# A change to a kernel

A Trainium2 kernel in raw Bass. Each change is traced through the code before it is run; then its result is given, and at the end why.

## The inputs

The reference program's inputs, by name, type and shape:

~~~text
x: float32 [4096, 128]
adj: float32 [4096, 4096]
L0_gnn_W1: float32 [128, 128]
L0_gnn_b1: float32 [128]
L0_gnn_W2: float32 [128, 128]
L0_gnn_b2: float32 [128]
L1_gnn_ff0_w: float32 [2, 128, 128]
L1_gnn_ff1_w: float32 [2, 128, 128]
L1_gnn_attn_w: float32 [2, 256]
L1_gnn_g1: float32 [128]
L1_gnn_b1: float32 [128]
L1_gnn_g2: float32 [128]
L1_gnn_b2: float32 [128]
~~~

## The kernel

This version passes the check below. Parts that the changes do not touch are left out, as marked.

~~~python
import math
from contextlib import ExitStack
import concourse.bass as bass
from concourse import mybir
F32 = mybir.dt.float32
BF16 = mybir.dt.bfloat16
U8 = mybir.dt.uint8
I32 = mybir.dt.int32
ALU = mybir.AluOpType
ACT = mybir.ActivationFunctionType
AX_X = mybir.AxisListType.X
P = 128
GW = 512
BPG = GW // P
WIDE = 1024
JB = 2
RING = 4
# ... lines 18 to 23 left out
        self.turn, self.step, self.start = turn, step, start
# ... lines 25 to 30 left out
def at_turn(count):
    if isinstance(count, Count):
        assert count.start >= 0, count.start
        return count.turn * count.step + count.start
    return count
def bcast(column, n):
    return column.unsqueeze(2).broadcast_to([column.shape[0], column.shape[1], n])
def build(nc, t, out):
    N, C = t["adj"].shape[0], t["W1"].shape[0]
    K = (t["weights"].shape[1] - C - 6) // (3 * C + 2)
    B = N // P
    NG = N // GW
    NI = B // RING
    SN = 2
    HB = 3
    G = N // WIDE
    GB = WIDE // P
# ... lines 48 to 53 stand in the diff
    ctx = ExitStack()
    with ctx:
        block_scope = ctx
        def sb(name, shape, dtype, scope=None):
            return (scope or block_scope).enter_context(nc.sbuf_tensor(name, shape, dtype))
        def sem(name):
            return block_scope.enter_context(nc.semaphore(name))
        W = sb("W", [P, 4, B, C], F32)
        weights = sb("weights", [P, t["weights"].shape[1] + 1], F32)
        KC = K * C
        w2 = weights[:, 0:C]
        ff0, ff0T, ff1T = (weights[:, C + m * KC:C + (m + 1) * KC].rearrange("p (k c) -> p k c", c=C) for m in range(3))
        attnT = weights[:, C + 3 * KC:C + 3 * KC + 2 * K].rearrange("p (k s) -> p k s", s=2)
        vec = weights[:, C + 3 * KC + 2 * K:C + 3 * KC + 2 * K + 7]
        b1_col, b2_col = vec[:, 4:5], vec[:, 5:6]
        Z0, X1, Z1, ACC = range(4)
        ident = sb("ident", [P, P], F32)
        ident_u8 = sb("ident_u8", [P, P], U8)
# ... lines 72 to 101 left out
        Rrow = sb("Rrow", [P, 2, WIDE], F32)
# ... lines 103 to 121 left out
        sumsq = sb("sumsq", [P, GB], F32)
        rs = sb("rs", [P, GB], F32)
        fin_bn = sb("fin_bn", [P, GB, 6], F32)
        fin_mv = sb("fin_mv", [P, GB, 2], F32)
        fin_scale = sb("fin_scale", [P, GB], F32)
        fin_shift = sb("fin_shift", [P, GB], F32)
        tail_bn = sb("tail_bn", [P, GB, 6], F32)
        tail_mv = sb("tail_mv", [P, GB, 2], F32)
        tail_scale = sb("tail_scale", [P, GB], F32)
        tail_shift = sb("tail_shift", [P, BPG], F32)
        exp_shift = sb("exp_shift", [P, 1], F32)
        x1 = W[:, X1, :, :]
        xT0 = W[:, Z0, :, :].rearrange("p b c -> p (b c)")
        colacc = xT0
        raw_sums = xT0
        dinv_row = W[:, X1, :, :].rearrange("p b c -> p (b c)")
        rowbuf = W[:, Z1:ACC + 1, :, :].rearrange("p u b c -> p u (b c)")
# ... lines 139 to 155 stand in the diff
        Yw = sb("Yw", [P, B, C], F32)
        A = sb("A", [P, B, 2 * C + 1], F32)
        numS = sb("numS", [P, WIDE], F32)
        mix = sb("mix", [P, GB, 2, C], F32)
        squares = sb("squares", [P, GB, C], F32)
        final = sb("final", [P, GB, C], F32)
        ps = ctx.enter_context(nc.psum_tensor("ps", [P, 8, GW], F32))
        def sems(names):
            return [sem(name) for name in names.split()]
# ... lines 165 to 170 stand in the diff
        col_loaded = [sem(f"col_loaded{s}") for s in range(RING)]
        mask_stored = sems("mask_stored0 mask_stored1")
        mask_loaded = [sem(f"mask_loaded{s}") for s in range(TS)]
        xw_done, xw_ready, rowsum_done, deg_step, deg_ready, root_ready = sems(
            "xw_done xw_ready rowsum_done deg_step deg_ready root_ready")
        stat_ready, diag_ready, dinv_ready, pe_block, agg_done, h_summed, hT_ready, hw_done, g_ready, g_copied, mask_made, tile_step = sems(
            "stat_ready diag_ready dinv_ready pe_block agg_done h_summed hT_ready hw_done g_ready g_copied mask_made tile_step")
        own_ready, colown_done, colacc_done, colrow_ready, colpart_step = sems(
            "own_ready colown_done colacc_done colrow_ready colpart_step")
        weights_done, weights_read, gain_mix_ready, mix_step, products_ready, consts_ready, centred = sems(
            "weights_done weights_read gain_mix_ready mix_step products_ready consts_ready centred")
        raw_ready, tr_done, rows_ready, stats_ready, moments_ready, scale_ready, r2_ready, pool_step = sems(
            "raw_ready tr_done rows_ready stats_ready moments_ready scale_ready r2_ready pool_step")
        x1_ready, st_done, st_step, st_ready, s_turned, s_copied, s_stored = sems(
            "x1_ready st_done st_step st_ready s_turned s_copied s_stored")
        first_capped, first_row, first_relu, first_masked, half_relu, half_masked, early_step, early_ready, early_turned, early_copied, early_stored = sems(
            "first_capped first_row first_relu first_masked half_relu half_masked early_step early_ready early_turned early_copied early_stored")
        span_turned, top_step, top_done = sems("span_turned top_step top_done")
        mix_turned, mixT_ready, mix_done, mix_ready, z_done, z_read = sems(
            "mix_turned mixT_ready mix_done mix_ready z_done z_read")
        span_step, span_ready, npass_step, npass_ready = sems("span_step span_ready npass_step npass_ready")
        gref_step, below_ready, inside_step, exp_ready, weigh_step, yw_ready = sems(
            "gref_step below_ready inside_step exp_ready weigh_step yw_ready")
        row_in, row_capped, row_ready, relu_made, t_made, chunk_done = sems(
            "row_in row_capped row_ready relu_made t_made chunk_done")
        ref_step, drop_ready, factor_ready, kept = sems("ref_step drop_ready factor_ready kept")
        num_copied, fold_done, fold_read, inv_ready, att_made, squared, rs_step, rs_ready = sems(
            "num_copied fold_done fold_read inv_ready att_made squared rs_step rs_ready")
        y_scaled, y_ready, exp_y_ready, part_summed, sum_ready = sems(
            "y_scaled y_ready exp_y_ready part_summed sum_ready")
        fin_stats, fin_moments, fin_step, fin_scaled, fin_shifted, out_ready, stored = sems(
            "fin_stats fin_moments fin_step fin_scaled fin_shifted out_ready stored")
        act_gate, dve_gate, pool_gate, sp_gate = sems("act_gate dve_gate pool_gate sp_gate")
        half_done, tail_mixed, tail_stats, tail_moments, tail_step, tail_scaled, tail_shifted, tail_written, tail_ready = sems(
# ... lines 205 to 210 stand in the diff
        def row_of(tensor, g):
            return tensor[:, bass.ds(g * GW, GW)]
        def bank(g):
            return ps[:, bass.ds(g, 1), :].rearrange("p o n -> p (o n)")
        def dram_block(tensor, b):
            return tensor[bass.ds(b, 1), :, :].rearrange("o p n -> (o p) n")
        def group(k):
            return slice(k * BPG, (k + 1) * BPG)
        def cols(k, n=P):
            return slice(k * n, (k + 1) * n)
        ROW_CREDIT, COL_CREDIT = 2, RING
        STORE_CREDIT = 16
        MASK_CREDIT = B + COL_CREDIT
        AHEAD = 2
        LATE = AHEAD + RING
        ROUNDS = NI - 3
# ... lines 227 to 236 stand in the diff
            return [range(h * NG // 2, (h + 1) * NG // 2), range((1 - h) * NG // 2, (2 - h) * NG // 2)]
        WEIGHTS_AT = B - RING
        ROWS_IN = [16 * (B // 2)] * 2
        MAX_PASSES = 1 << 12
        ZR = B // 2
        Z_FIRST, Z_BANKS, Z_WAITING = 4, 4, 8
        QUARTERS = [(j, part) for j in range(JB) for part in range(2)]
        HALVED = range(1, 3)
        PHASE = NC
        EARLY = 6
        def more_passes(eng):
            eng.wait_ge(npass_ready, 1)
            return eng.value_load(npass[0:1, 0:1], min_val=0, max_val=MAX_PASSES)
        def late(n):
            if n < AHEAD:
                return rowbuf[:, n, :], ROUNDS * RING + AHEAD + RING + n
            return colbuf[:, n - AHEAD, :], ROUNDS * RING + AHEAD + n - AHEAD
        def head_slice(tensor, h):
            return tensor[:, bass.ds(h, 1), :].rearrange("p o n -> p (o n)")
        def blocks_of(k, part=None):
            lo = k * GB + (0 if part is None else part * BPG)
            return slice(lo, lo + (GB if part is None else BPG))
        def half_of(part):
            return slice(part * BPG, (part + 1) * BPG)
        def mixed_half(part, which):
            return mix[:, half_of(part), bass.ds(which, 1), :].rearrange("p b o c -> p b (o c)")
        tail_rows = numS[:, :].rearrange("p (b c) -> p b c", c=C)
        SPLIT = NC - TS
        LOG_K = math.log(K)
        PIECES = [slice(0, BPG), slice(BPG, BPG + 2), slice(BPG + 2, GB)]
        TAIL_BANK = 0
        def plane(which, blocks):
            return W[:, bass.ds(which, 1), blocks, :].rearrange("p o b c -> p (o b) c")
        block = ctx.enter_context(nc.Block())
        @block.sync
# ... lines 272 to 277 stand in the diff
                for lo, hi in row_parts(b):
                    sp.dma_start(rowbuf[:, b % 2, lo:hi], adj_rows[b, :, lo:hi])\
                        .then_inc((row_loaded if hi == N else half_loaded)[b % 2], 16)
                sp.wait_ge(pe_block, b + 1)
                if b >= RING:
                    sp.wait_ge(colacc_done, b - RING + 1)
                for own, landed in zip(near(b), (near_loaded[u], col_loaded[u])):
                    sp.dma_start(colbuf[:, u, own], adj_cols[b, :, own]).then_inc(landed, 16)
                if b == WEIGHTS_AT:
                    sp.dma_start(weights[:, 0:t["weights"].shape[1]], t["weights"]).then_inc(consts, 16)
            sp.wait_ge(colacc_done, B - 2)
# ... lines 289 to 295 stand in the diff
                sp.wait_ge(mask_made, turn + (1 + MASK_CREDIT))
                sp.dma_start(colbuf[:, u, :], dram_block(adj_cols, b)).then_inc(col_loaded[u], 16)
            for u in range(RING):
                reload(u, AHEAD + u, u)
            for n in range(AHEAD):
                sp.wait_ge(pe_block, RING + n + (1 + MASK_CREDIT))
                sp.wait_ge(mask_made, RING + n + (1 + MASK_CREDIT))
                sp.dma_start(late(n)[0], dram_block(adj_cols, late(n)[1])).then_inc(row_loaded[n], 16)
            with sp.Fori(1, ROUNDS) as i:
                for u in range(RING):
                    reload(u, i * RING + (AHEAD + u), i * RING + (AHEAD + u))
            for u in range(RING):
                reload(u, ROUNDS * RING + AHEAD + u, ROUNDS * RING + AHEAD + u)
            def source_row(h, g):
                sp.dma_start(Rrow[:, g % 2, :], s_dram[bass.ds(h, 1), cols(g, WIDE)].rearrange("o n -> (o n)").partition_broadcast(P))\
                    .then_inc(row_in, 16)
            def store(f, k):
                sp.wait_ge(out_ready, at_turn(f + 1))
                sp.dma_start(out_v[:, blocks_of(k), :], final[:, :, :]).then_inc(stored, 16)
            def phase(q, g, next_h, f):
                for c in range(NC):
                    sp.wait_ge(t_made, at_turn(q * (G * NC) + (g * NC + c + 1)))
                    sp.dma_start(mring[:, c % TS, :, :],
                                 mask_dram[cols(c, JB), :, cols(g, WIDE)].rearrange("b p n -> p b n"))\
                        .then_inc(mask_loaded[c % TS], 16)
                    if c == 6:
                        if isinstance(q, int) and g == 0:
                            sp.wait_ge(s_stored, 16)
                        else:
                            sp.wait_ge(relu_made, at_turn(q * (G * NC) + g * NC))
# ... lines 326 to 328 left out
            for n in range(LATE):
                turn = B - LATE + n
                sp.wait_ge(mask_made, turn + (1 + MASK_CREDIT))
                sp.dma_start(dram_block(mask_dram, late(n)[1]), mtile[:, turn % SN, :]).then_inc(mask_stored[turn % SN], 16)
            sp.wait_ge(early_stored, 16)
            source_row(0, 0)
            sp.wait_ge(agg_done, 2 * NG)
            for s in range(SN):
                sp.wait_ge(mask_stored[s], 16 * (B // SN) + STORE_CREDIT)
            sp.sem_inc(stored, 16)
            n = None
            for g in range(G):
                if g == G - 1:
                    more = more_passes(sp)
                phase(0, g, 0 if g < G - 1 else (more == 0), None)
            with sp.Fori(0, more * 2 + 1) as turn:
# ... lines 345 to 349 left out
            for n, own in enumerate(PIECES):
                sp.wait_ge(*((tail_written, 1) if n == 0 else (tail_ready, n)))
                sp.dma_start(out_v[:, (G - 1) * GB + own.start:(G - 1) * GB + own.stop, :], tail_rows[:, own, :]).then_inc(stored, 16)
            sp.wait_ge(stored, at_turn((last_phase + 2) * 16))
            sp.sem_inc(sp_gate, 1)
        @block.gpsimd
        def _(pool):
            pool.memset(ident[:, :], 0.0).then_inc(ident_ready, 1)
            pool.memset(half[:, :], -0.5).then_inc(ident_ready, 1)
            pool.wait_ge(ident_ready, 2)
            pool.affine_select(out=ident[:, :], in_=ident[:, :], compare_op=ALU.not_equal, fill=1.0, base=0,
                               pattern=[[-1, P]], channel_multiplier=1).then_inc(ident_ready, 1)
            pool.wait_ge(ident_ready, 3)
            pool.tensor_copy(ident_u8[:, :], ident[:, :]).then_inc(ident_ready, 1)
            pool.memset(ones[:, :], 1.0).then_inc(consts_ready, 1)
            pool.memset(keeps[:, 0:1], 1.0).then_inc(consts_ready, 1)
            pool.memset(keeps[:, 1:2], 0.0).then_inc(consts_ready, 1)
            pool.memset(mixed[:, :, 2 * C:2 * C + 1], 1.0 / C).then_inc(consts_ready, 1)
            def spread_scale(b):
# ... lines 369 to 381 stand in the diff
            pool.partition_all_reduce(y_bias[:, :, :].rearrange("p k c -> p (k c)"),
                                      bff[:, :, :].rearrange("p k c -> p (k c)"), P, bass.bass_isa.ReduceOp.add)\
                .then_inc(consts_ready, 1)
            pool.wait_ge(products_ready, 3)
            pool.partition_all_reduce(wag_mean[:, :], wag[:, :], P, bass.bass_isa.ReduceOp.add).then_inc(consts_ready, 1)
            pool.partition_all_reduce(g_mean[:, :, :].rearrange("p k c -> p (k c)"),
                                      gff[:, :, :].rearrange("p k c -> p (k c)"), P, bass.bass_isa.ReduceOp.add)\
                .then_inc(consts_ready, 1)
            pool.wait_ge(consts, 16)
            pool.wait_ge(skip_loaded, 16)
            pool.wait_ge(dinv_ready, B)
            for k in range(NG):
                own = raw_sums[:, cols(k, GW)]
                pool.tensor_scalar(own, own, b2_col, None, ALU.add).then_inc(skip_step, 1)
                pool.wait_ge(skip_step, k + 1)
                pool.tensor_tensor(own, own, dinv_row[:, cols(k, GW)], ALU.mult).then_inc(skip_ready, 1)
            done = [0]
            def pstep(instruction):
                done[0] += 1
                instruction.then_inc(pool_step, 1)
                pool.wait_ge(pool_step, done[0])
# ... lines 403 to 414 left out
            for k in range(NG):
                scale_rows(k)
                scale_again(k)
            def row_scale(m, part):
# ... lines 419 to 424 left out
                pool.tensor_tensor(rs[:, half_of(part)], rs[:, half_of(part)], half[:, 0:BPG], ALU.pow).then_inc(rs_ready, 1)
# ... lines 426 to 459 left out
        def _(act):
# ... lines 461 to 465 left out
            for k in range(NG):
                act.wait_ge(xw_done, k + 1)
                act.activation(xw_g[:, group(k), :].rearrange("p b c -> p (b c)"), ps[:, k, :], ACT.Copy).then_inc(xw_ready, 1)
            for b in range(B):
                parts = row_parts(b)
                for part, (lo, hi) in enumerate(parts):
                    act.wait_ge((row_loaded if hi == N else half_loaded)[b % 2], 16 * (b // 2 + 1))
                    row = rowbuf[:, b % 2, lo:hi]
# ... lines 474 to 477 left out
            for k in range(NG):
                act.wait_ge(h_summed, k + 1)
                act.activation(hT[:, k % HB, :], hT[:, k % HB, :], ACT.Relu).then_inc(hT_ready, 1)
# ... lines 481 to 485 left out
            act.wait_ge(g_ready, NG)
            def supply(turn, u, b):
                act.wait_ge(pe_block, turn + (MASK_CREDIT - 1))
                act.activation(stat[:, u, :], block_of(xw_g, b), ACT.Copy).then_inc(g_copied, 1)
            def store_mask(turn, b, tile):
                act.wait_ge(mask_made, turn + (1 + MASK_CREDIT))
                act.dma_start(dram_block(mask_dram, b), mtile[:, tile, :]).then_inc(mask_stored[tile], 16)
# ... lines 493 to 535 left out
            def exp_row(ph, slot):
                act.wait_ge(row_capped, at_turn(ph + 1))
                act.activation(Rrow[:, slot, :], Rrow[:, slot, :], ACT.Exp, scale=1.0 - SLOPE).then_inc(row_ready, 1)
            def relus(q, g, c):
# ... lines 540 to 543 left out
                for j in range(JB):
                    last = act.activation(T[:, c % TS, j, :], Rrow[:, g % 2, :], ACT.Relu,
                                          scale=ratio[:, c * JB + j:c * JB + j + 1], bias=small[:, 8:9])
                last.then_inc(relu_made, 1)
            def exp_half_row(part):
                act.wait_ge(*((first_capped, 1) if part == 0 else (row_capped, 1)))
                own = Rrow[:, 0, cols(part, GW)]
                act.activation(own, own, ACT.Exp, scale=1.0 - SLOPE).then_inc(first_row if part == 0 else row_ready, 1)
            def relu_quarter(n):
                j, part = QUARTERS[n]
                act.wait_ge(first_row if part == 0 else row_ready, 1)
                act.activation(T[:, 0, j, cols(part, GW)], Rrow[:, 0, cols(part, GW)], ACT.Relu,
                               scale=ratio[:, j:j + 1], bias=small[:, 8:9])\
                    .then_inc(first_relu if n < len(QUARTERS) - 1 else relu_made, 1)
            def relu_halves(c):
                for j in range(JB):
                    act.activation(T[:, c % TS, j, :], Rrow[:, 0, :], ACT.Relu, scale=ratio[:, c * JB + j:c * JB + j + 1],
# ... lines 561 to 564 left out
            def copy_sums(m, k):
# ... lines 566 to 568 left out
                lo = (k % 2) * 2
                act.activation(numS[:, :], ps[:, lo:lo + 2, :].rearrange("p a n -> p (a n)"), ACT.Copy).then_inc(num_copied, 2)
            def copy_half(q, part):
# ... lines 572 to 578 left out
                act.activation(numS[:, cols(part, GW)], ps[:, (G - 1) % 2 * 2 + part, :], ACT.Copy).then_inc(num_copied, 1)
            def square(m, h, part):
# ... lines 581 to 583 left out
                for i in range(part * BPG, (part + 1) * BPG):
# ... lines 585 to 587 left out
            def scale_y(m, h, part):
# ... lines 589 to 591 left out
                for i in range(part * BPG, (part + 1) * BPG):
# ... lines 593 to 602 left out
            def final_rows(f, k, dst, part):
# ... lines 604 to 607 left out
                for i in range(part * BPG, (part + 1) * BPG):
# ... lines 609 to 612 left out
            def ending(s, m, h, k, finish, last_pass):
                if s == 4 and k == G - 1:
                    copy_half(last_pass, 1)
                elif s == 4:
# ... lines 617 to 683 left out
            tail_exp(2)
            final_rows(previous - 2, G - 2, ACC - 3, 1)
            act.wait_ge(tail_shifted, 1)
            for i in range(BPG):
                last = act.activation(tail_rows[:, i, :], W[:, Z0, (G - 1) * GB + i, :], ACT.Identity,
                                      scale=tail_scale[:, i:i + 1], bias=tail_shift[:, i:i + 1])
            last.then_inc(tail_written, 1)
        @block.vector
        def _(v):
            v.sem_inc(rowsum_done, ROW_CREDIT)
            v.sem_inc(mask_made, MASK_CREDIT)
            v.sem_inc(t_made, TS)
            v.memset(zeros[:, :], 0.0).then_inc(zeros_ready, 1)
            v.memset(small[:, 8:9], -1.0).then_inc(zeros_ready, 1)
            v.memset(small[:, 9:10], 1.0).then_inc(zeros_ready, 1)
            v.memset(exp_shift[:, :], 1.0 - LOG_K).then_inc(zeros_ready, 1)
# ... lines 700 to 735 stand in the diff
                    v.scalar_tensor_tensor(out=small[:, 0:1], in0=rowpart[:, b % 2, 0:1], scalar=colpart[:, :],
                                           in1=rowpart[:, b % 2, 1:2], op0=ALU.add, op1=ALU.add).then_inc(deg_step, 1)
                else:
                    v.tensor_scalar(small[:, 0:1], rowpart[:, b % 2, 0:1], colpart[:, :], None, ALU.add).then_inc(deg_step, 1)
                v.wait_ge(deg_step, b * DS + 1)
                v.tensor_scalar(small[:, 1:2], small[:, 0:1], TINY, None, ALU.max).then_inc(deg_ready, 1)
                v.tensor_scalar(small[:, 2:3], small[:, 0:1], 0.0, TINY, ALU.is_gt, ALU.add).then_inc(deg_step, 1)
                v.wait_ge(deg_step, b * DS + 2)
                v.wait_ge(root_ready, b + 1)
                d = d_all[:, b:b + 1]
                v.reciprocal(small[:, 4:5], small[:, 3:4]).then_inc(deg_step, 1)
                v.wait_ge(deg_step, b * DS + 3)
                v.scalar_tensor_tensor(out=small[:, 6:7], in0=small[:, 4:5], scalar=small[:, 1:2], in1=small[:, 4:5],
                                       op0=ALU.mult, op1=ALU.mult).then_inc(deg_step, 1)
                v.wait_ge(deg_step, b * DS + 4)
                v.tensor_scalar(small[:, 7:8], small[:, 6:7], -0.5, 1.5, ALU.mult, ALU.add).then_inc(deg_step, 1)
                v.wait_ge(deg_step, b * DS + 5)
                v.scalar_tensor_tensor(out=d, in0=small[:, 4:5], scalar=small[:, 7:8], in1=small[:, 2:3],
                                       op0=ALU.mult, op1=ALU.mult).then_inc(deg_step, 1)
# ... lines 755 to 762 stand in the diff
                v.wait_ge(deg_step, b * DS + 7)
                if b >= RING:
                    v.wait_ge(dinv_ready, b - RING + 1)
                v.tensor_scalar(diag[:, u, :], ident[:, :], dinv_all[:, b:b + 1], None, ALU.mult).then_inc(diag_ready, 1)
                if HB2 < b < B - 1:
                    add_rest(b)
            v.tensor_tensor(d2_all[:, :], d_all[:, :], d_all[:, :], ALU.mult).then_inc(mix_step, 1)
            v.wait_ge(consts, 16)
            v.scalar_tensor_tensor(out=eps_all[:, :], in0=dinv_all[:, :], scalar=LN_EPS, in1=dinv_all[:, :],
                                   op0=ALU.mult, op1=ALU.mult)
            v.tensor_tensor(vec[:, 6:7], vec[:, 1:2], vec[:, 0:1], ALU.subtract).then_inc(mix_step, 1)
            v.wait_ge(mix_step, 2)
            v.tensor_scalar(vec[:, 6:7], vec[:, 6:7], 1.0 / C, None, ALU.mult).then_inc(mix_step, 1)
            v.wait_ge(mix_step, 3)
            v.tensor_scalar(gain_mix[:, :], ident[:, :], vec[:, 0:1], vec[:, 6:7], ALU.mult, ALU.add).then_inc(gain_mix_ready, 1)
            def add_first_bias(k):
                v.wait_ge(agg_done, k + 1)
                v.wait_ge(dinv_ready, (k + 1) * BPG)
                if k >= HB:
                    v.wait_ge(hw_done, k - HB + 1)
                v.scalar_tensor_tensor(out=hT[:, k % HB, :], in0=dinv_row[:, cols(k, GW)], scalar=b1_col, in1=ps[:, k, :],
# ... lines 784 to 788 left out
            for k in range(NG + SN):
                if k < NG:
# ... lines 791 to 802 left out
            for head in range(K):
                at = (1 - head) * C
                v.tensor_reduce(row_mean[:, head:head + 1], mixed[:, head, at:at + C], AX_X, ALU.add).then_inc(mix_step, 1)
# ... lines 806 to 812 left out
            def add_self(block, b):
                own = block[:, bass.ds(b * P, P)]
                v.tensor_tensor(own, own, ident[:, :], ALU.add).then_inc(own_ready, 1)
            def make_mask(turn, block, b, tile, stored):
                v.wait_ge(mask_stored[tile], stored)
                v.tensor_scalar(mtile[:, tile, :], block, 0.0, None, ALU.is_gt).then_inc(tile_step, 1)
                v.wait_ge(tile_step, turn + 1)
                own = mtile[:, tile, bass.ds(b * P, P)]
                v.tensor_tensor(own, own, ident_u8[:, :], ALU.max).then_inc(mask_made, 1)
            for turn, (u, b) in enumerate(FIRST_TURNS):
# ... lines 823 to 826 left out
                make_mask(turn, (rowbuf if turn >= RING else colbuf)[:, u, :], b, turn % SN, 16 * (turn // SN + 1))
# ... lines 828 to 832 left out
            with v.Fori(0, ROUNDS) as i:
                for u in range(RING):
                    v.wait_ge(col_loaded[u], i * 16 + 16 * (NI + 1))
                    add_self(colbuf[:, u, :], i * RING + (AHEAD + u))
                    v.wait_ge(own_ready, i * RING + (AHEAD + u + 1))
                    make_mask(i * RING + (len(FIRST_TURNS) + u), colbuf[:, u, :], i * RING + (AHEAD + u), u % SN,
# ... lines 839 to 851 left out
            def add_features(k):
                v.wait_ge(agg_done, NG + k + 1)
                v.wait_ge(skip_ready, k + 1)
                own = raw_sums[:, cols(k, GW)]
                v.tensor_tensor(own, ps[:, k, :], own, ALU.add).then_inc(raw_ready, 1)
            def stats(k):
                v.wait_ge(tr_done, k + 1)
                for ib in range(BPG):
                    last = v.bn_stats(bn[:, k * BPG + ib, :], ps[:, k, cols(ib)])
                last.then_inc(stats_ready, 1)
            def moments(k):
                v.wait_ge(stats_ready, k + 1)
                for b in range(k * BPG, (k + 1) * BPG):
                    last = v.bn_aggr(mv[:, b, :], bn[:, b, :])
                last.then_inc(moments_ready, 1)
            def normalise(k):
                v.wait_ge(scale_ready, k + 1)
                for b in range(k * BPG, (k + 1) * BPG):
                    last = v.tensor_scalar(x1[:, b, :], ps[:, k, cols(b % BPG)], mv[:, b, 0:1], rstd[:, b:b + 1],
# ... lines 871 to 874 left out
            for k in range(NG - 1):
# ... lines 876 to 892 left out
            stats(NG - 1)
            moments(NG - 1)
            normalise(NG - 2)
            normalise(NG - 1)
            v.wait_ge(st_done, NG)
            v.wait_ge(scale_ready, NG)
# ... lines 899 to 901 left out
            v.wait_ge(r2_ready, NG)
# ... lines 903 to 907 left out
            v.tensor_reduce(span[:, 0:K], st[:, K:2 * K, :], AX_X, ALU.max).then_inc(span_step, 1)
            v.tensor_reduce(span[:, K:2 * K], st[:, K:2 * K, :], AX_X, ALU.min).then_inc(span_step, 1)
# ... lines 910 to 924 left out
            def cap_row(ph, slot):
                v.wait_ge(row_in, at_turn(ph * 16 + 16))
                v.tensor_scalar(Rrow[:, slot, :], Rrow[:, slot, :], gref[:, CUR:CUR + 1], WINDOW, ALU.add, ALU.min)\
                    .then_inc(row_capped, 1)
            def cap_half_row(part):
                v.wait_ge(row_in, 16)
                own = Rrow[:, 0, cols(part, GW)]
                v.tensor_scalar(own, own, gref[:, CUR:CUR + 1], WINDOW, ALU.add, ALU.min)\
                    .then_inc(first_capped if part == 0 else row_capped, 1)
            def mask_quarter(n):
# ... lines 935 to 937 left out
                own = T[:, 0, j, cols(part, GW)]
                v.scalar_tensor_tensor(out=own, in0=own, scalar=1.0, in1=mring[:, 0, j, cols(part, GW)],
# ... lines 940 to 1011 left out
            def take_sums(m, k, part, first_pass, bank=4):
# ... lines 1013 to 1015 left out
                if first_pass:
                    v.tensor_copy(A[:, blocks, :], ps[:, 4:4 + BPG, 0:2 * C + 1]).then_inc(fold_read, 1)
                else:
# ... lines 1019 to 1021 left out
                    for i, b in enumerate(range(k * GB + part * BPG, k * GB + (part + 1) * BPG)):
# ... lines 1023 to 1025 left out
            def mix_rows(m, h, k, part):
# ... lines 1027 to 1031 left out
                for i in range(part * BPG, (part + 1) * BPG):
# ... lines 1033 to 1037 left out
            def add_bias(m, h, part):
# ... lines 1039 to 1042 left out
                v.tensor_tensor(y, y, head_slice(y_bias, h).unsqueeze(1).broadcast_to([P, BPG, C]), ALU.add).then_inc(y_ready, 1)
# ... lines 1044 to 1058 left out
            def final_stats(m, h, k, part):
# ... lines 1060 to 1062 left out
                for i in range(part * BPG, (part + 1) * BPG):
# ... lines 1064 to 1094 left out
            v.tensor_reduce(highest[:, :], ps[0:2 * K, 6, 0:P], AX_X, ALU.max).then_inc(top_step, 1)
            v.wait_ge(top_step, 1)
            v.tensor_scalar(top_diag[:, :], ident[0:2 * K, 0:2 * K], highest[:, :], None, ALU.mult).then_inc(top_step, 1)
# ... lines 1098 to 1112 left out
            for g in range(G):
                if g == G - 1:
                    more = more_passes(v)
                for c in range(NC):
                    if g == 0 and c in HALVED:
                        mask_halves(c)
                    elif g > 0 or c > 0:
                        mask(0, g, c)
                    if g == 0:
# ... lines 1122 to 1126 left out
                        if c == 5:
                            v.wait_ge(npass_step, 2)
                            v.tensor_reduce(small[:, 6:7], npass_f[:, :], AX_X, ALU.max).then_inc(npass_step, 1)
# ... lines 1130 to 1151 left out
                    elif c == 12:
                        cap_row(g + 1, (g + 1) % 2)
            with v.Fori(0, more * 2 + 1) as turn:
# ... lines 1155 to 1158 left out
                for g in range(G):
                    for c in range(NC):
# ... lines 1161 to 1175 left out
                        elif c == 12:
# ... lines 1177 to 1179 left out
            def tail_sums(n):
                own = PIECES[n]
                for i in range(own.start, own.stop):
                    b = (G - 1) * GB + i
                    v.wait_ge(fold_done, at_turn(last_phase * 2 + (2 + i - BPG)))
                    last = v.scalar_tensor_tensor(out=A[:, b, :], in0=ps[:, TAIL_BANK + i - BPG, 0:2 * C + 1],
# ... lines 1186 to 1205 left out
            def tail_elu(n, stage):
                own = PIECES[n]
                blocks = slice((G - 1) * GB + own.start, (G - 1) * GB + own.stop)
# ... lines 1209 to 1263 left out
            v.scalar_tensor_tensor(out=tail_shift[:, :], in0=tail_mv[:, 0:BPG, 0], scalar=-1.0, in1=tail_scale[:, 0:BPG],
# ... lines 1265 to 1268 left out
        def _(pe):
            def multiply(*args, **kw):
                return pe.matmul(*args, skip_group_check=True, **kw)
            def zero_banks(start, stop, k):
                return multiply(ps[:, k, :], zeros[:, 0:P], zeros[:, :], start=start, stop=stop)
            def aggregate(u, blocks):
                for k in range(NG):
                    last = multiply(ps[:, k, :], stat[:, u, :], blocks[:, u, cols(k, GW)], start=False, stop=False)
                return last
            def times_w2(k):
                pe.wait_ge(hT_ready, k + 1)
                for ib in range(BPG):
                    last = multiply(ps[:, k, cols(ib)], hT[:, k % HB, cols(ib)], w2[:, :], start=True, stop=True)
                last.then_inc(hw_done, 1)
            pe.sem_inc(pe_block, COL_CREDIT)
            pe.sem_inc(chunk_done, TS)
            pe.wait_ge(first_loaded, 16)
            for k in range(NG):
                pe.wait_ge(x_loaded[k * XP // NG], 16)
                for b in range(k * BPG, (k + 1) * BPG):
                    last = multiply(ps[:, k, cols(b % BPG)], xT0[:, cols(b)], w1[:, :], start=True, stop=True)
                last.then_inc(xw_done, 1)
            pe.wait_ge(ident_ready, 4)
            pe.wait_ge(zeros_ready, 3)
            for k in range(NG):
# ... lines 1294 to 1303 stand in the diff
                    for u in range(RING):
                        pe.wait_ge(stat_ready, i * RING + (u + 1))
                        aggregate_halves(u, i, first_turn * RING)
            for u in range(RING):
                pe.wait_ge(stat_ready, (NI - 1) * RING + (u + 1))
                if u < RING - 1:
                    aggregate_halves(u, NI - 1, B - 1)
                else:
                    pe.wait_ge(near_loaded[u], NI * 16)
                    pe.wait_ge(col_loaded[u], NI * 16)
            pe.wait_ge(consts, 16)
            for i in range(NG + SN):
                k = i
                if k < NG:
                    last = multiply(ps[:, k, :], stat[:, u, :], colbuf[:, u, cols(k, GW)], start=False, stop=k < NG - 1)
                    last.then_inc(agg_done if k < NG - 1 else pe_block, 1)
                if k == NG - 1:
                    multiply(ps[:, k, 0:2], zeros[:, 0:P], zeros[:, 0:2], start=False, stop=True).then_inc(agg_done, 1)
                if 0 <= i - SN < NG:
# ... lines 1323 to 1325 left out
            for head in range(K):
                multiply(ps[:, 0, cols(head)], gain_mix[:, :], ff0T[:, head, :], start=True, stop=True)
            for head in range(K):
                last = multiply(ps[:, 0, K * C + 2 * head:K * C + 2 * head + 2], ff0[:, head, :], attnT[:, head, :],
                                start=True, stop=True)
            last.then_inc(weights_done, 1)
            pe.wait_ge(g_ready, NG)
            for turn, (u, b) in enumerate(FIRST_TURNS):
# ... lines 1334 to 1336 left out
                for k in BANK_ORDER:
                    if turn == 0 and k == 0:
                        pe.wait_ge(weights_read, K + 1)
                    last = multiply(ps[:, k, :], xw_g[:, b, :], (rowbuf if turn >= RING else colbuf)[:, u, cols(k, GW)],
                                    start=turn == 0, stop=False)
                last.then_inc(pe_block, 1)
            with pe.Fori(0, ROUNDS) as i:
                for u in range(RING):
# ... lines 1345 to 1347 left out
                    aggregate(u, colbuf).then_inc(pe_block, 1)
            def late_sums(k, some):
                for n in some:
# ... lines 1351 to 1357 left out
                    last = multiply(ps[:, k, :], xw_g[:, b, :], block[:, cols(k, GW)], start=False, stop=n == LATE - 1)
                if n == LATE - 1:
                    last.then_inc(agg_done, 1)
            def turn_sums(k):
                pe.wait_ge(raw_ready, k + 1)
                for ib in range(BPG):
                    last = pe.transpose(ps[:, k, cols(ib)], raw_sums[:, cols(k * BPG + ib)], ident[:, :])
                last.then_inc(tr_done, 1)
            def sources(k):
# ... lines 1367 to 1369 left out
                for ib in range(BPG):
                    b = k * BPG + ib
                    last = multiply(ps[:, 0, cols(b, 2 * K)], raw_sums[:, cols(b)], wag[:, :], start=True, stop=True)
                last.then_inc(st_done, 1)
            def multiply_z(r):
# ... lines 1375 to 1378 left out
                for i in range(2):
                    last = multiply(ps[:, 2 + r % Z_BANKS, cols(i, 2 * C)], raw_sums[:, cols(2 * r + i)],
# ... lines 1381 to 1387 left out
            for k in range(2, NG):
# ... lines 1389 to 1395 left out
                if k == EARLY:
                    pe.wait_ge(x1_ready, 2)
                    pe.transpose(ps[0:GB, 1, 0:P], early_st[:, :], ident[:, :]).then_inc(early_turned, 1)
            turn_sums(NG - 1)
            pe.wait_ge(mix_step, 9)
            pe.wait_ge(early_copied, 1)
            for head in range(K):
                at = (1 - head) * C
                last = pe.transpose(ps[:, 1, cols(head)], mixed[:, head, at:at + C], ident[:, :])
            last.then_inc(mix_turned, 1)
            for k in range(NG - 3, NG):
# ... lines 1407 to 1410 left out
            for head in range(K):
                last = multiply(ps[:, 1, cols(K + head)], mixT[:, head, :], gff[:, head, :], start=True, stop=True)
# ... lines 1413 to 1415 left out
            pe.wait_ge(x1_ready, NG - 1)
            pe.transpose(ps[0:2 * K, 6, 0:P], span[:, :], ident[:, :]).then_inc(span_turned, 1)
            multiply_z(3)
            pe.wait_ge(top_step, 2)
            pe.wait_ge(x1_ready, NG)
            multiply(ps[:, 7, 0:2 * K], ones[0:2 * K, :], top_diag[:, :], start=True, stop=True).then_inc(top_done, 1)
            pe.transpose(ps[0:K * B, 6, P:2 * P], st[:, 0:K, :].rearrange("p k b -> p (k b)"), ident[:, :]).then_inc(s_turned, 1)
# ... lines 1423 to 1425 left out
            def chunk(q, g, c):
# ... lines 1427 to 1429 left out
                if c == 0:
                    if not isinstance(q, int) or g >= 2:
                        pe.wait_ge(num_copied, at_turn(q * (2 * G) + 2 * (g - 1)))
                    elif g == 1:
# ... lines 1434 to 1436 left out
                for j in range(JB):
                    for part in range(2):
                        last = multiply(ps[:, (g % 2) * 2 + part, :], Yw[:, c * JB + j, :], T[:, c % TS, j, cols(part, GW)],
                                        start=c == 0 and j == 0, stop=c == NC - 1 and j == JB - 1)
                last.then_inc(chunk_done, 1)
            def first_chunk():
                pe.wait_ge(yw_ready, 1)
                for n, (j, part) in enumerate(QUARTERS):
                    pe.wait_ge(*((first_masked, n + 1) if n < len(QUARTERS) - 1 else (t_made, TS + 1)))
                    last = multiply(ps[:, part, :], Yw[:, j, :], T[:, 0, j, cols(part, GW)], start=j == 0, stop=False)
                last.then_inc(chunk_done, 1)
            def chunk_blocks(c):
                pe.wait_ge(yw_ready, c + 1)
                for j in range(JB):
                    pe.wait_ge(*((half_masked, c) if j == 0 else (t_made, c + TS + 1)))
                    for part in range(2):
                        last = multiply(ps[:, part, :], Yw[:, c * JB + j, :], T[:, c % TS, j, cols(part, GW)],
                                        start=False, stop=False)
                last.then_inc(chunk_done, 1)
            def chunk_half(q, g, c, part):
                if part == 0:
                    pe.wait_ge(t_made, at_turn(q * (G * NC) + (g * NC + c + TS + 1)))
                for j in range(JB):
                    last = multiply(ps[:, (g % 2) * 2 + part, :], Yw[:, c * JB + j, :], T[:, c % TS, j, cols(part, GW)],
# ... lines 1461 to 1463 left out
                elif c == NC - 1:
                    last.then_inc(half_done, 1)
            def fold_sums(m, h, part):
# ... lines 1467 to 1470 left out
                for ib in range(BPG):
                    last = multiply(ps[:, 4 + ib, 0:2 * C + 1], numS[:, cols(part * BPG + ib)],
# ... lines 1473 to 1482 left out
            for g in range(G):
                for c in range(NC):
                    if g == G - 1 and c >= SPLIT:
                        chunk_half(0, g, c, 0)
                    elif g == 0 and c == 0:
                        first_chunk()
                    elif g == 0 and c in HALVED:
# ... lines 1490 to 1510 left out
            for ib in range(BPG):
                multiply(ps[:, TAIL_BANK + ib, 0:2 * C + 1], numS[:, cols(BPG + ib)], mixed[:, 1, :], start=True, stop=True)\
                    .then_inc(fold_done, 1)
_INS = ["xT", "adj", "adjT", "W1", "weights"]
def kernel(x, adj, L0_gnn_W1, L0_gnn_b1, L0_gnn_W2, L0_gnn_b2, L1_gnn_ff0_w, L1_gnn_ff1_w, L1_gnn_attn_w,
# ... lines 1516 to 1524 left out
    given = {
        "xT": x.T, "adj": adj, "adjT": np.asarray(adj).T, "W1": L0_gnn_W1,
# ... lines 1527 to 1535 left out
~~~

## The check

Each version is built for the chip and then run in the instruction-level simulator with its race detector on. The run must end, and the outputs must be finite and agree with the reference within bounds. A version can fail by a data race, a semaphore race, a deadlock, NaN or inf, wrong values, a read of memory that it has not written, or a refusal by the build. The simulator fills memory that was never written with NaN and refuses most reads of bytes that still belong to an earlier tile. The race detector takes semaphore waits and drains, with what follows from them, as order. Queue order serves between TensorE's matmuls and transposes, except in the row-tile case below; on another engine it does not order a compute instruction's write after an earlier compute instruction's read, whatever the distance. It also counts as data races, when nothing orders them, two engines on one PSUM bank and 32-partition quadrant, reads included; two matmuls from different row tiles of one tiling mode into one bank and quadrant; and two Pool instructions in which different Q7 cores both read or both write the same 16 partitions, the cores being counted from each operand's start partition. A wait on an engine's compute instruction covers its earlier compute instructions. Most reads of SBUF or PSUM bytes last written under another tensor's name are refused, padding included.

## Change 1, to the kernel above

~~~diff
--- before.py
+++ after.py
@@ -48,6 +48,8 @@
     NC = B // JB
     TS = 4
     XP = 2
+    CB, CR = BPG, B // 2
+    CP = 2
     assert C == P and K == 2 and RING == BPG and NI > 3 and NG == 8 and G == 4 and NC == 16
     mask_dram = nc.dram_tensor("mask", [B, P, N], U8).ap()
     s_dram = nc.dram_tensor("s_src", [K, N], F32).ap()
@@ -139,17 +141,21 @@
         first = ExitStack()
         colbuf = sb("colbuf", [P, RING, N], F32, first)
         xw_g = sb("xw_g", [P, B, C], F32, first)
-        mtile = sb("mtile", [P, 2, N], U8, first)
         stat = sb("stat", [P, RING, C], F32, first)
         diag = sb("diag", [P, RING, C], F32, first)
-        hT = sb("hT", [P, HB, GW], F32, first)
         rowpart = sb("rowpart", [P, 2, 2], F32, first)
         colpart = sb("colpart", [P, 1], F32, first)
-        colrow = sb("colrow", [P, 2, P], F32, first)
-        colown = sb("colown", [P, P], F32, first)
+        corner_part = Rrow[:, 0, 0:CB * P]
+        colrow = Rrow[:, 1, 0:2 * P].rearrange("p (s c) -> p s c", s=2)
+        colown = Rrow[:, 1, 2 * P:3 * P]
         zeros = sb("zeros", [P, GW], BF16, first)
         w1 = sb("w1", [P, C], F32, first)
         gain_mix = sb("gain_mix", [P, P], F32, first)
+        held = ExitStack()
+        corner = sb("corner", [P, CR, CB * P], F32, held)
+        held.close()
+        mtile = sb("mtile", [P, 2, N], U8, first)
+        hT = sb("hT", [P, HB, GW], F32, first)
         first.close()
         T = sb("T", [P, TS, JB, WIDE], F32)
         mring = sb("mring", [P, TS, JB, WIDE], U8)
@@ -165,6 +171,8 @@
         x_loaded = [sem(f"x_loaded{k}") for k in range(XP)]
         first_loaded, consts, skip_loaded, ident_ready, zeros_ready, skip_step, skip_ready = sems(
             "first_loaded consts skip_loaded ident_ready zeros_ready skip_step skip_ready")
+        corner_loaded = [sem(f"corner_loaded{k}") for k in range(CP)]
+        corner_summed = sem("corner_summed")
         near_loaded = [sem(f"near_loaded{s}") for s in range(RING)]
         row_loaded = sems("row_loaded0 row_loaded1")
         half_loaded = sems("half_loaded0 half_loaded1")
@@ -205,6 +213,7 @@
             "half_done tail_mixed tail_stats tail_moments tail_step tail_scaled tail_shifted tail_written tail_ready")
         adj_rows = t["adj"].rearrange("(b p) n -> b p n", p=P)
         adj_cols = t["adjT"].rearrange("(b p) n -> b p n", p=P)
+        corner_cols = t["adjT"].rearrange("(b p) n -> p b n", p=P)
         out_v = out.rearrange("(b p) c -> p b c", p=P)
         def block_of(tensor, b):
             return tensor[:, bass.ds(b, 1), :].rearrange("p o n -> p (o n)")
@@ -227,10 +236,13 @@
         BANK_ORDER = list(range(1, NG)) + [0]
         FIRST_TURNS = [(u, B - RING + u) for u in range(RING)] + [(u, u) for u in range(AHEAD)]
         def row_parts(b):
-            lo, mid = b * P, (b + (B - b) // 2) * P
+            from_block = CR if b < CB else b
+            lo, mid = from_block * P, (from_block + (B - from_block) // 2) * P
             return [(lo, mid), (mid, N)] if N - lo >= N // 4 else [(lo, N)]
         HB2 = B // 2
         def near(b):
+            if b < CR:
+                return slice(CB * P, N // 2), slice(N // 2, N)
             return cols(b // HB2, N // 2), cols(1 - b // HB2, N // 2)
         def near_groups(b):
             h = b // HB2
@@ -272,6 +284,8 @@
         def _(sp):
             for k in range(XP):
                 sp.dma_start(xT0[:, cols(k, N // XP)], t["xT"][:, cols(k, N // XP)]).then_inc(x_loaded[k], 16)
+            for k in range(CP):
+                sp.dma_start(corner[:, cols(k, CR // CP), :], corner_cols[:, cols(k, CR // CP), 0:CB * P]).then_inc(corner_loaded[k], 16)
             for b in range(B):
                 u = b % RING
                 sp.wait_ge(rowsum_done, b + 1)
@@ -289,7 +303,7 @@
             for u in range(AHEAD):
                 sp.wait_ge(rowsum_done, B + ROW_CREDIT)
                 sp.dma_start(rowbuf[:, u, :], dram_block(adj_cols, u)).then_inc(row_loaded[u], 16)
-            sp.wait_ge(colrow_ready, B - 1)
+            sp.wait_ge(colrow_ready, B)
             sp.dma_start(raw_sums, t["xT"]).then_inc(skip_loaded, 16)
             def reload(u, b, turn):
                 sp.wait_ge(pe_block, turn + (1 + MASK_CREDIT))
@@ -369,13 +383,14 @@
                 pool.wait_ge(diag_ready, b + 1)
                 pool.partition_all_reduce(dinv_row[:, cols(b)], diag[:, b % RING, :], P, bass.bass_isa.ReduceOp.add)\
                     .then_inc(dinv_ready, 1)
-            for b in range(1, B):
-                pool.wait_ge(colown_done, b)
-                if b >= 3:
-                    pool.wait_ge(colpart_step, 3 * (b - 2))
+            for b in range(B):
+                pool.wait_ge(colown_done, b + 1)
+                if b >= 2:
+                    pool.wait_ge(colpart_step, 3 * (b - 1))
                 pool.partition_all_reduce(colrow[:, b % 2, :], colacc[:, cols(b)], P, bass.bass_isa.ReduceOp.add)\
                     .then_inc(colrow_ready, 1)
-                spread_scale(b - 1)
+                if b >= 1:
+                    spread_scale(b - 1)
             spread_scale(B - 1)
             pool.wait_ge(products_ready, 2)
             pool.partition_all_reduce(s_const[:, :], wab[:, :], P, bass.bass_isa.ReduceOp.add).then_inc(consts_ready, 1)
@@ -700,36 +715,48 @@
             v.wait_ge(ident_ready, 4)
             DS = 7
             def add_rest(b):
-                before, rest = (b - 1) % RING, slice((b + 1) * P, N)
+                before, rest = (b - 1) % RING, slice(max(b + 1, CB) * P, N)
+                if b < CB:
+                    v.wait_ge(near_loaded[before], 16 * ((b - 1) // RING + 1))
                 if b <= HB2:
                     v.wait_ge(col_loaded[before], 16 * ((b - 1) // RING + 1))
                 if b == 1:
                     v.tensor_copy(colacc[:, rest], colbuf[:, before, rest]).then_inc(colacc_done, 1)
                 else:
                     v.tensor_tensor(colacc[:, rest], colacc[:, rest], colbuf[:, before, rest], ALU.add).then_inc(colacc_done, 1)
+            def over_corner(out, rows, columns, done):
+                v.tensor_reduce(out, corner[:, rows, columns].rearrange("p j n -> p n j"), AX_X, ALU.add).then_inc(done, 1)
+            def corner_sums(b):
+                own = cols(b)
+                over_corner(colacc[:, own], slice(CR // CP, CR), own, corner_summed)
+                v.wait_ge(corner_summed, b + 2)
+                v.tensor_tensor(colacc[:, own], colacc[:, own], corner_part[:, own], ALU.add).then_inc(colown_done, 1)
+            v.wait_ge(corner_loaded[0], 16)
+            over_corner(corner_part[:, :], slice(0, CR // CP), slice(0, CB * P), corner_summed)
+            v.wait_ge(xw_done, NG)
+            v.wait_ge(corner_loaded[1], 16)
+            corner_sums(0)
             for b in range(B):
                 u = b % RING
-                if b == 0:
-                    v.memset(colpart[:, :], 1.0).then_inc(colpart_step, 1)
-                    v.wait_ge(xw_done, NG)
-                else:
-                    before, own = (b - 1) % RING, cols(b)
+                before, own = (b - 1) % RING, cols(b)
+                if b >= CB:
+                    if b == CB:
+                        v.wait_ge(near_loaded[before], 16 * ((b - 1) // RING + 1))
                     if b == HB2:
                         v.wait_ge(col_loaded[before], 16 * ((b - 1) // RING + 1))
-                    if b == 1:
-                        v.tensor_copy(colacc[:, own], colbuf[:, before, own]).then_inc(colown_done, 1)
-                    else:
-                        v.wait_ge(colacc_done, b - 1)
-                        v.tensor_tensor(colacc[:, own], colacc[:, own], colbuf[:, before, own], ALU.add).then_inc(colown_done, 1)
-                    v.wait_ge(colrow_ready, b)
-                    v.tensor_tensor(colown[:, :], colrow[:, b % 2, :], ident[:, :], ALU.mult).then_inc(colpart_step, 1)
-                    v.wait_ge(colpart_step, 3 * b - 1)
-                    v.tensor_reduce(colpart[:, :], colown[:, :], AX_X, ALU.add).then_inc(colpart_step, 1)
-                    v.wait_ge(colpart_step, 3 * b)
-                    v.tensor_scalar(colpart[:, :], colpart[:, :], 1.0, None, ALU.add).then_inc(colpart_step, 1)
-                    if b <= HB2:
-                        add_rest(b)
+                    v.wait_ge(colacc_done, b - 1)
+                    v.tensor_tensor(colacc[:, own], colacc[:, own], colbuf[:, before, own], ALU.add).then_inc(colown_done, 1)
+                elif b + 1 < CB:
+                    corner_sums(b + 1)
+                v.wait_ge(colrow_ready, b + 1)
+                v.tensor_tensor(colown[:, :], colrow[:, b % 2, :], ident[:, :], ALU.mult).then_inc(colpart_step, 1)
                 v.wait_ge(colpart_step, 3 * b + 1)
+                v.tensor_reduce(colpart[:, :], colown[:, :], AX_X, ALU.add).then_inc(colpart_step, 1)
+                v.wait_ge(colpart_step, 3 * b + 2)
+                v.tensor_scalar(colpart[:, :], colpart[:, :], 1.0, None, ALU.add).then_inc(colpart_step, 1)
+                if 1 <= b <= HB2:
+                    add_rest(b)
+                v.wait_ge(colpart_step, 3 * b + 3)
                 parts = row_parts(b)
                 v.wait_ge(rowsum_done, b + (1 + ROW_CREDIT))
                 if len(parts) == 2:
@@ -755,8 +782,11 @@
                 v.wait_ge(deg_step, b * DS + 6)
                 v.wait_ge(pe_block, b + 1)
                 v.wait_ge(xw_ready, b // RING + 1)
-                v.wait_ge(near_loaded[u], 16 * (b // RING + 1))
-                own = colbuf[:, u, cols(b)]
+                if b < CB:
+                    own = corner[:, b, cols(b)]
+                else:
+                    v.wait_ge(near_loaded[u], 16 * (b // RING + 1))
+                    own = colbuf[:, u, cols(b)]
                 v.tensor_tensor(own, own, ident[:, :], ALU.add)
                 v.tensor_scalar(stat[:, u, :], xw_g[:, b, :], d, None, ALU.mult).then_inc(stat_ready, 1)
                 v.reciprocal(dinv_all[:, b:b + 1], d).then_inc(deg_step, 1)
@@ -1294,10 +1324,13 @@
                 pe.wait_ge(xw_ready, k + 1)
                 zero_banks(True, False, k)
             def aggregate_halves(u, turn, b):
+                if b < CR:
+                    multiply(ps[:, 0, :], stat[:, u, :], block_of(corner, turn * RING + u), start=False, stop=False)
                 for groups, landed in zip(near_groups(b), (near_loaded[u], col_loaded[u])):
                     pe.wait_ge(landed, turn * 16 + 16)
                     for k in groups:
-                        last = multiply(ps[:, k, :], stat[:, u, :], colbuf[:, u, cols(k, GW)], start=False, stop=False)
+                        if k > 0 or b >= CR:
+                            last = multiply(ps[:, k, :], stat[:, u, :], colbuf[:, u, cols(k, GW)], start=False, stop=False)
                 last.then_inc(pe_block, 1)
             for first_turn, end_turn in ((0, NI // 2), (NI // 2, NI - 1)):
                 with pe.Fori(first_turn, end_turn) as i:
~~~

### Trace

1. The hunks in order, with N=4096, B=32, NG=8, NI=8, C=128.
- Constants: CB=4, CR=16, CP=2.
- Buffers: `colrow`, `colown` and new `corner_part` become views of `Rrow`. `corner` [128,16,512] F32 is allocated in `held` and freed. `mtile` and `hT` are allocated after it.
- Semaphores: `corner_loaded[0..1]`, `corner_summed`.
- `corner_cols`: a view of adjT.
- `row_parts` and `near` change for b<4 and b<16.
- Sync: two corner loads; the `colrow_ready` wait goes to B.
- Pool: its column loop starts at b=0.
- Vector: corner sums, new `colpart_step` numbers, and the self-add for b<4 goes to `corner`.
- TensorE: bank 0 reads `corner` for blocks 0 to 15.

2. Is the degree still complete? Block b needs the sum of its adj rows over all columns. adjT row-block j, columns of b, supplies adj[b, block j]. For b<4, `row_parts` gives lo=2048, mid=3072, so rowbuf supplies blocks 16 to 31. The corner supplies blocks 0 to 15: `slice(0, CR // CP)` is 0:8 and `slice(CR // CP, CR)` is 8:16. The two cover every column once, and `colpart + 1.0` adds the self term. For b=4, lo=512; columns 512 onward of `colacc` get block 0 by `tensor_copy` at b=1, then blocks 1 and 2 at b=2 and b=3. At b=4 block 3 goes to cols(4) through `own` and to 640: through `add_rest`. For b=31 the path is the former one. The sum closes.

3. Two parts still exist exactly for b<=24, since b<4 gives N-lo=2048>=1024. Increment counts on `half_loaded` and `row_loaded` do not move.

4. Is an unloaded part of colbuf read? For b<16, columns 0:512 are not loaded. `add_rest` starts at max(b+1,4)*128>=512; the self-add for b=4..15 lies in 512:2048; TensorE skips k=0 when b<16. Blocks 16 to 31 load in full, so FIRST_TURNS blocks 28 to 31 are whole. No such read exists.

5. Waits on near data. `add_rest(1)` waits `near_loaded[0]`>=16 and `col_loaded[0]`>=16, covering 512:2048 and 2048:4096. At b=4 the extra wait on `near_loaded[3]`>=16 comes before `own`. At b=5, block 4's near half was waited by the self-add of b=4. At b=16, cols(16) is in block 15's far half, and the `col_loaded` wait stands. Could block 4's load meet the wait for 16? It is issued after `colacc_done`>=1, which follows `add_rest(1)`; no.

6. Vector order without the old `colacc_done` wait for b=2,3. `add_rest(2)` reads what `add_rest(1)` wrote on the same engine, and the Trainium skill's Vector page says the pipeline drain does not make that safe. Between them stands `v.wait_ge(deg_step, b * DS + 1)` for b=1, on a later Vector instruction, and a wait covers earlier ones. At b=4, `colacc_done`>=3 matches `add_rest` 1 to 3. Ordered.

7. Corner sums. The first reduction makes `corner_summed` 1, `corner_sums(0)` makes 2 and waits b+2=2, `corner_sums(3)` makes 5 and waits 5. Each add therefore has both inputs complete. `colacc` lies on `xT0`; `v.wait_ge(xw_done, NG)` precedes its first write, so the TensorE reads of x are over. The self-add writes corner rows 0 to 3 only; rows 0:8 were summed before the wait for 2, and later sums read 8:16. Operands are [128,512,8] or [128,128,8] F32, inner step 512 elements, reduced along the free dimension, which Vector can do.

8. Pool and Vector handshake. `colown_done`: 1 before the loop, 2, 3, 4 in b=0,1,2, nothing in b=3, 5 in b=4. Pool trip b waits b+1. At b=2 Pool reuses `colrow` slot 0 and waits `colpart_step`>=3, which trip 0 reaches (1, 2, 3); at b=31 it waits 90, and trip 29 ends at 90. Vector waits `colrow_ready`>=b+1. `spread_scale(0)` comes after reduction 1, whose `colown_done`=2 is raised before Vector needs anything from it. No cycle: at b=4 Vector needs `dinv_ready`>=1, given in Pool trip 1. The last `colrow_ready` is 32, equal to the new Sync wait, so `raw_sums` is loaded after the last read of `colacc`.

9. TensorE. Who orders `corner` for it? Vector waits both `corner_loaded`, does the self-add, then raises `stat_ready`, which covers the earlier add. Trips i=0..3 with u=0..3 index 4*i+u=0..15, all in range; the second Fori passes b=16 and issues no corner read. Bank 0 gets one matmul per block, 512 columns, `start=False`, after `zero_banks`. `last` comes from k=7, so `pe_block` covers the corner matmul. The moving operand has a loop-dependent offset. No other printed TensorE line in a Fori shows that, while ACT uses `block_of(xw_g, b)` so. The Trainium skill does not say that a moving operand may not have one; this stays a small build risk.

10. Overlaid memory. `mtile` takes corner bytes 0 to 8K, `hT` 8K to 14K. `hT` is first written after `agg_done`, raised after all block matmuls on TensorE; Vector's own corner reads are covered by its many waits. `mtile` is written later on Vector. Each read of `hT` or `mtile` follows a full write under that name. After `first.close()`, the end of A, numS, mix, squares and final lie over the corner region. The first numS write needs chunk sums, hence `t_made`, hence mask loads, which Sync issues after all `mask_stored` waits. Ordered.

11. `Rrow` views. `corner_part` is 0:512 of slot 0, `colrow` 0:256 and `colown` 256:384 of slot 1; disjoint, same tensor name. `source_row(0, 0)` waits `early_stored`, long after. Left-out lines could touch `Rrow` earlier, and nothing printed does.

12. Space. The `first` scope grows to about 118 KiB (64+16+2+2+2+32) against about 108 KiB for the later set. W, Rrow, weights and small tiles give about 77 KiB, so some 195 KiB of roughly 208 is visible. Lines 72 to 121 are partly left out, so the total cannot be formed; small tensors of about 10 KiB would still fit.

13. Weighing: counts, data and orders close. The riskiest new access is the TensorE read of `corner`, closed by `stat_ready` following the self-add and both `corner_loaded` waits. What remains is a build refusal over space or the loop-indexed operand, neither shown by a printed line. The forecast is a pass.

Verdict before the run: it passes the check (chance of passing: 77 in 100).

### Result

The version passed the check. It also gave the right result on a Trainium2 chip.

## Why change 1 passed

A near version failed with a data race:

~~~text
RaceCondition: Single-core race (core 0)
READ(colbuf) without proper synchronization with prior op WRITE(colbuf) that updates near_loaded3 to 16, but this READ only waited on near_loaded3 >= 0. The prior op is SDMA packets on HWDGE queue of SP (qSPDynamicHW) engines 0,1,2,3,4,5,6,7,8,9,10,11,12,13,14,15 (#18 on engine 0).
Prior Instruction I-78 :  SP DMACopy wait:S[pe_block]>=4 out=[dt.float32@colbuf_set+12800:[[16384, 128], [1, 1536]]] in=[dt.float32@in_adjT_set+1573376:[[4096, 128], [1, 1536]]] queue=qSPDynamicHW mode=Copy oob_is_err=True cce_op=AluOpType.bypass single_packet=False ant_dge_precooked=True  update:S[near_loaded3]+=16
[cut]
~~~

From that version to this one:

~~~diff
--- before.py
+++ after.py
@@ -717,4 +717,6 @@
             def add_rest(b):
                 before, rest = (b - 1) % RING, slice(max(b + 1, CB) * P, N)
+                if b < CB:
+                    v.wait_ge(near_loaded[before], 16 * ((b - 1) // RING + 1))
                 if b <= HB2:
                     v.wait_ge(col_loaded[before], 16 * ((b - 1) // RING + 1))
@@ -739,4 +741,6 @@
                 before, own = (b - 1) % RING, cols(b)
                 if b >= CB:
+                    if b == CB:
+                        v.wait_ge(near_loaded[before], 16 * ((b - 1) // RING + 1))
                     if b == HB2:
                         v.wait_ge(col_loaded[before], 16 * ((b - 1) // RING + 1))
~~~

The easiest place to break was Vector's read of `colbuf` for blocks 0 to 3. In the old kernel each trip's self-add waited `near_loaded[u]`, so the next trip's read of that slot was covered. The change sends the self-adds of b<4 to `corner`, and that wait leaves with them.

Two added waits replace it. One stands in `add_rest` under `if b < CB:`, the other ahead of `own` under `if b == CB:`. At b=4 `before` is 3 and the wait is for 16. Block 7 cannot supply that 16, since its load waits `colacc_done`>=4, which `add_rest(4)` raises only later.

The near version lacks both waits. Its message shows the write at element 12800 = 3*4096+512, 1536 wide: slot 3, columns 512 to 2048, and a reader that waited `near_loaded3`>=0. The read is likely the b=4 add on columns 512 to 640, which has no `col_loaded` wait before it. For slots 0 to 2, `add_rest` still waited `col_loaded`; the Trainium skill's DMA page says that a semaphore write lands after every earlier write of its SDMA engine, which likely explains why slot 3 is named.

The deciding rule is in the message and the DMA page: data that Sync loads counts as landed only behind a wait for its completion count or, as for slots 0 to 2, for that of a later load on the same queue and SDMA engines.

The trace in hindsight. The forecast was right. Step 5 decided it: it names the extra wait on `near_loaded[3]`>=16 before `own` at b=4, the very slot in the near version's message, and it rules out a later load meeting the count for slot 0 (block 4), though not for slot 3 (block 7), where the same argument holds. No step that decides the result is false, but step 10 is loose: the first `agg_done` comes with block 31's bank 0 matmul, before that block's other banks are done, which is harmless because TensorE reads `corner` only for blocks 0 to 15. Step 13 ranks the TensorE read of `corner` as riskiest, while the near version broke at the place of step 5. Step 11 rests on left-out lines for earlier uses of `Rrow`, and step 12 cannot form the total, leaving room for about 10 KiB of unseen small tensors. The pass settles the doubts of steps 9 and 12: the loop-indexed moving operand builds and the space suffices.

To carry over. When a change moves some trips of a loop to another buffer, list the semaphore waits that went with the old access, and check whether a later trip's read of the old buffer relied on them, above all at the first trip after the switch.
